# A change to a kernel

A Trainium2 kernel in raw Bass. Each change is traced through the code before it is run; then its result is given, and at the end why.

## The inputs

The reference program's inputs, by name, type and shape:

~~~text
dense_ctx: float32 [2048, 16]
ids: int32 [2048, 27]
tbl_0: float32 [12500, 128]
tbl_1: float32 [1250, 128]
tbl_2: float32 [1250, 128]
tbl_3: float32 [12500, 128]
tbl_4: float32 [12500, 128]
tbl_5: float32 [1250, 128]
tbl_6: float32 [1250, 128]
tbl_7: float32 [1000, 128]
tbl_8: float32 [1000, 128]
tbl_9: float32 [12500, 128]
tbl_10: float32 [125000, 128]
tbl_11: float32 [1250, 128]
tbl_12: float32 [12500, 128]
tbl_13: float32 [12500, 128]
tbl_14: float32 [12500, 128]
tbl_15: float32 [12500, 128]
tbl_16: float32 [1000, 128]
tbl_17: float32 [1000, 128]
tbl_18: float32 [1000, 128]
tbl_19: float32 [1000, 128]
tbl_20: float32 [1250, 128]
tbl_21: float32 [1000, 128]
tbl_22: float32 [1000, 128]
tbl_23: float32 [1250, 128]
tbl_24: float32 [1000, 128]
tbl_25: float32 [1250, 128]
tbl_26: float32 [1000, 128]
W_top1: float32 [367, 512]
b_top1: float32 [512]
W_top2: float32 [512, 256]
b_top2: float32 [256]
W_top3: float32 [256, 1]
~~~

## The kernel

This version passes the check below. Lines that stand in the diff are not repeated here, as marked.

~~~python
import concourse.bass as bass
from concourse import mybir
from contextlib import ExitStack
VOCAB = [12500, 1250, 1250, 12500, 12500, 1250, 1250, 1000, 1000, 12500, 125000, 1250, 12500, 12500,
         12500, 12500, 1000, 1000, 1000, 1000, 1250, 1000, 1000, 1250, 1000, 1250, 1000]
F = len(VOCAB)
D = 128
SAMPLES = 2048
DENSE = 16
H1, H2 = 512, 256
P = 128
BLOCK = 256
# ... lines 13 to 28 stand in the diff
FILL = 16
GBANKS = BLOCK // (QUADS * FILL)
RING = (F - 1) // 2
WRAPPED = F + RING
ZCHUNKS = 3
AROWS = F // ZCHUNKS
ZROWS = AROWS * RING
DROWS = [0, 5, 11]
DFROM = [0, 0, 5]
# ... lines 38 to 51 stand in the diff
    with ctx:
        def sb(name, shape, dt):
            return ctx.enter_context(nc.sbuf_tensor(name, shape, dt))
        def pb(name):
            return ctx.enter_context(nc.psum_tensor(name, [P, 512], f32))
        def sem(name):
# ... lines 58 to 104 stand in the diff
        picked_copied = sem("picked_copied")
        turned = sem("turned")
        turned_copied = sem("turned_copied")
# ... lines 108 to 165 stand in the diff
                sp.dma_start(rows[:, F:WRAPPED], gram[:, 0:RING]).then_inc(gram_stored, 16)
# ... lines 167 to 181 stand in the diff
            sp.wait_ge(y_stored, 16)
        @block.gpsimd
        def _(pool):
            pool.iota(row_int[:], pattern=[[1, CHUNKS]], base=0, channel_multiplier=CHUNKS)\
                .then_inc(rows_counted, 1)
            pool.memset(ident[:], 0.0).then_inc(ident_zeroed, 1)
            pool.wait_ge(ident_zeroed, 1)
            pool.affine_select(out=ident[:], in_=ident[:], compare_op=ALU.not_equal, fill=1.0, base=0,
                               pattern=[[-1, P]], channel_multiplier=1).then_inc(ident_made, 1)
            def step(b, p, u):
                pool.wait_ge(idx_in[p], (u + 1) * 16)
                pool.sem_inc(gathers_begun, 1)
                for h in range(HALVES):
                    for g in range(NG):
                        pool.indirect_dma_start(
                            emb[:, p, h, g], None, tables[GATHERED[g]],
                            bass.IndirectOffsetOnAxis(idx[:, p, h, g:g + 1], 0),
                        ).then_inc(gathered[p][h][g // GROUP], 16)
# ... lines 200 to 409 stand in the diff
    import concourse.bacc as _bacc
    from concourse import mybir as _mybir
    from concourse.bass_utils import run_bass_kernel_spmd as _run
    nc = _bacc.Bacc("TRN2", target_bir_lowering=False, num_devices=1)
    given = {n: _np.asarray(a) for n, a in inputs.items()}
# ... lines 415 to 421 stand in the diff
        "w1_dense": given["W_top1"][F * (F - 1) // 2:],
        "b1": given["b_top1"], "w2": given["W_top2"], "b2": given["b_top2"], "w3": given["W_top3"],
    }
    laid |= {f"tbl_{f}": given[f"tbl_{f}"] for f in range(F)}
    arrays, ap = {}, {}
    for name, a in laid.items():
        a = _np.ascontiguousarray(a)
        arrays[f"in_{name}"] = a
        ap[name] = nc.dram_tensor(f"in_{name}", a.shape, _mybir.dt.from_np(a.dtype), kind="ExternalInput").ap()
    out = nc.dram_tensor("out_y", (P, BLOCKS * HALVES), _mybir.dt.float32, kind="ExternalOutput").ap()
    dlrm_tower(nc, ap["ids_g"], ap["ids_p"], [ap[f"tbl_{f}"] for f in range(F)], ap["dense_t"],
               ap["w1_pairs"], ap["w1_dense"], ap["b1"], ap["w2"], ap["b2"], ap["w3"], out)
    y = _run(nc, [arrays], core_ids=[0]).results[0]["out_y"]
    y = y.reshape(QUADS // HALVES, HALVES, HSPAN, BLOCKS, HALVES).transpose(3, 1, 4, 0, 2)
    return _np.ascontiguousarray(y.reshape(SAMPLES, 1))
~~~

## The check

Each version is built for the chip and then run in the instruction-level simulator with its race detector on. The run must end, and the outputs must be finite and agree with the reference within bounds. A version can fail by a data race, a semaphore race, a deadlock, NaN or inf, wrong values, a read of memory that it has not written, or a refusal by the build. The simulator fills memory that was never written with NaN and refuses most reads of bytes that still belong to an earlier tile. The race detector takes semaphore waits and drains, with what follows from them, as order. Queue order serves between TensorE's matmuls and transposes, except in the row-tile case below; on another engine it does not order a compute instruction's write after an earlier compute instruction's read, whatever the distance. It also counts as data races, when nothing orders them, two engines on one PSUM bank and 32-partition quadrant, reads included; two matmuls from different row tiles of one tiling mode into one bank and quadrant; and two Pool instructions in which different Q7 cores both read or both write the same 16 partitions, the cores being counted from each operand's start partition. A wait on an engine's compute instruction covers its earlier compute instructions. Most reads of SBUF or PSUM bytes last written under another tensor's name are refused, padding included.

## Change 1, to the kernel above

~~~diff
--- before.py
+++ after.py
@@ -13,16 +13,17 @@
 BLOCKS = SAMPLES // BLOCK
 HALVES = BLOCK // P
 CHUNKS = 8
-PICKED = [f for f in range(F) if VOCAB[f] == 1000][:7]
+PICKED = [f for f in range(F) if VOCAB[f] == 1000][:9]
 GATHERED = [f for f in range(F) if f not in PICKED]
 ROWS = 1000 // CHUNKS
 PLACES = GATHERED + PICKED
 NG, NP = len(GATHERED), len(PICKED)
-PARTS = 3
-GROUP = 4
+ROWS_T = F + NP
+GROUP = 3
 GROUPS = NG // GROUP
 TBANKS = HALVES * GROUPS
 PBANKS = (NP + 1) // 2
+ONEHOTS = 4
 QUADS = 4
 SPAN = BLOCK // QUADS
 HSPAN = P // QUADS
@@ -38,14 +39,18 @@
 N1, N2 = H1 // P, H2 // P
 def pair_rows():
     rows = []
-    for a in range(F):
+    for c in range(ZCHUNKS):
         for k in range(1, RING + 1):
-            i, j = PLACES[a], PLACES[(a + k) % F]
-            i, j = max(i, j), min(i, j)
-            rows.append(i * (i - 1) // 2 + j)
+            for a in range(c * AROWS, (c + 1) * AROWS):
+                i, j = PLACES[a], PLACES[(a + k) % F]
+                i, j = max(i, j), min(i, j)
+                rows.append(i * (i - 1) // 2 + j)
     return rows
+def row_of(place, p):
+    return NP + place if p else F - 1 - place
 def dlrm_tower(nc, ids_g, ids_p, tables, dense_t, w1_pairs, w1_dense, b1, w2, b2, w3, out):
-    f32, bf16, i32, f16 = mybir.dt.float32, mybir.dt.bfloat16, mybir.dt.int32, mybir.dt.float16
+    f32, f32r = mybir.dt.float32, mybir.dt.float32r
+    i32, f16 = mybir.dt.int32, mybir.dt.float16
     ALU = mybir.AluOpType
     ACT = mybir.ActivationFunctionType
     ctx = ExitStack()
@@ -58,47 +63,51 @@
             return ctx.enter_context(nc.semaphore(name))
         idx = sb("idx", [P, 2, HALVES, NG], i32)
         emb = sb("emb", [P, 2, HALVES, NG, D], f32)
-        emb_t = sb("emb_t", [P, 2, F, BLOCK], f32)
-        parts = sb("parts", [ROWS, NP, PARTS, CHUNKS, D], bf16)
-        stage = sb("stage", [ROWS, 2, CHUNKS * D], f32)
-        rest = sb("rest", [ROWS, CHUNKS * D], f32)
-        ids_wide = sb("ids_wide", [ROWS, NP, BLOCK], i32)
-        ids_half = sb("ids_half", [ROWS, NP, BLOCK], f16)
+        emb_t = sb("emb_t", [P, ROWS_T, BLOCK], f32)
+        parts = sb("parts", [ROWS, NP, 2, CHUNKS, D], f32r)
+        ids_wide = sb("ids_wide", [ROWS, 2, 2 * BLOCK], i32)
+        ids_half = sb("ids_half", [ROWS, 2, 2 * BLOCK], f16)
         row_int = sb("row_int", [P, CHUNKS], i32)
         row_no = sb("row_no", [P, CHUNKS], f32)
-        onehot = sb("onehot", [ROWS, 4, 2, 2 * BLOCK], bf16)
+        onehot = sb("onehot", [ROWS, ONEHOTS, 2 * BLOCK], f32r)
         ident = sb("ident", [P, P], f32)
         gram = sb("gram", [P, F, SPAN], f32)
-        z = sb("z", [P, 2, ZCHUNKS, BLOCK], f32)
-        w1_sb = sb("w1_sb", [P, ZCHUNKS, H1], f32)
-        w2_sb = sb("w2_sb", [P, N1, H2], f32)
+        z = sb("z", [P, ZCHUNKS, BLOCK], f32)
+        z_parts = sb("z_parts", [P, 2, ZCHUNKS, BLOCK], f32r)
+        w1_parts = sb("w1_parts", [P, 2, ZCHUNKS, H1], f32r)
+        w2_parts = sb("w2_parts", [P, 2, N1, H2], f32r)
         w3_sb = sb("w3_sb", [P, N2], f32)
         b1_sb = sb("b1_sb", [P, N1], f32)
         b2_sb = sb("b2_sb", [P, N2], f32)
-        hid1 = sb("hid1", [P, N1, BLOCK], f32)
-        hid2 = sb("hid2", [P, N2, BLOCK], f32)
+        hid = sb("hid", [P, 2, BLOCK], f32)
+        hid1_parts = sb("hid1_parts", [P, 2, N1, BLOCK], f32r)
         y_sb = sb("y_sb", [P, BLOCKS, HALVES], f32)
+        stage = emb_t[0:ROWS, NP:F].rearrange("p f s -> p (f s)")
+        STAGES = (F - NP) * BLOCK // (CHUNKS * D)
+        w1_stage = emb_t[:, F:ROWS_T].rearrange("p f s -> p (f s)")
+        w2_stage = gram[:].rearrange("p f s -> p (f s)")
         gram_dram = nc.dram_tensor("gram_dram", (2, QUADS, 32, WRAPPED, SPAN), f32, kind="Internal").ap()
         p_turn = [pb(f"p_turn{i}") for i in range(2)]
         p_pick = [pb(f"p_pick{i}") for i in range(2)]
         p_gram = [pb(f"p_gram{i}") for i in range(2)]
         p_mlp = [pb(f"p_mlp{i}") for i in range(2)]
-        table_in = [sem(f"table_in{i}") for i in range(2)]
+        table_in = [sem(f"table_in{i}") for i in range(STAGES)]
         weights_in = sem("weights_in")
         idx_in = [sem(f"idx_in{i}") for i in range(2)]
-        wide_in = sem("wide_in")
+        wide_in = [sem(f"wide_in{i}") for i in range(2)]
         gathers_begun = sem("gathers_begun")
         gathered = [[[sem(f"gathered{p}{h}{g}") for g in range(GROUPS)] for h in range(HALVES)]
                     for p in range(2)]
+        z_in = sem("z_in")
         ident_zeroed = sem("ident_zeroed")
         ident_made = sem("ident_made")
         rows_counted = sem("rows_counted")
         rows_known = sem("rows_known")
         gram_zeroed = sem("gram_zeroed")
-        part_high = sem("part_high")
-        part_rest = sem("part_rest")
-        part_mid = sem("part_mid")
+        table_high = sem("table_high")
         table_split = sem("table_split")
+        weight_high = sem("weight_high")
+        weight_split = sem("weight_split")
         ids_halved = sem("ids_halved")
         onehot_made = sem("onehot_made")
         onehot_used = sem("onehot_used")
@@ -108,58 +117,89 @@
         gram_done = sem("gram_done")
         gram_copied = sem("gram_copied")
         gram_stored = sem("gram_stored")
-        z_in = [sem(f"z_in{i}") for i in range(2)]
+        z_high = sem("z_high")
+        z_split = sem("z_split")
         sum1_done = sem("sum1_done")
-        hid1_ready = sem("hid1_ready")
+        hid1_out = sem("hid1_out")
+        hid1_high = sem("hid1_high")
+        hid1_split = sem("hid1_split")
         sum2_done = sem("sum2_done")
-        hid2_ready = sem("hid2_ready")
+        hid2_out = sem("hid2_out")
         y_done = sem("y_done")
         y_copied = sem("y_copied")
         y_stored = sem("y_stored")
         WEIGHT_LOADS = ZCHUNKS + 2 + 4
+        WEIGHT_PIECES = ZCHUNKS + 1
         Z_LOADS = ZCHUNKS * QUADS + 2
+        ZK = [ZROWS + d for d in DROWS]
+        def before(b, p, u):
+            return b - 1, 1 - p, (u + p - 1)
+        def after(b, p, u):
+            return b + 1, 1 - p, (u + p)
+        def embeddings(p, place, n, sample, samples):
+            step = row_of(1, p) - row_of(0, p)
+            return bass.AP(emb_t, row_of(place, p) * BLOCK + sample,
+                           [[ROWS_T * BLOCK, P], [step * BLOCK, n]] + ([[1, samples]] if samples > 1 else []))
+        def is_(b, n):
+            return isinstance(b, int) and b == n
         def blocks(eng, step):
             step(0, 0, 0)
             with eng.Fori(0, BLOCKS // 2 - 1) as i:
                 step(i * 2 + 1, 1, i)
                 step(i * 2 + 2, 0, i + 1)
             step(BLOCKS - 1, 1, BLOCKS // 2 - 1)
+        def tables_of(w):
+            return range(2 * w, min(2 * w + 2, NP))
         block = ctx.enter_context(nc.Block())
         @block.sync
         def _(sp):
             def load_idx(b, p):
                 sp.dma_start(idx[:, p], ids_g[bass.ds(b, 1)].rearrange("o p h g -> (o p) h g"))\
                     .then_inc(idx_in[p], 16)
-            def load_wide(b):
-                sp.dma_start(ids_wide[:], ids_p[bass.ds(b, 1)].rearrange("o n s -> o (n s)")
-                             .broadcast_to([ROWS, NP * BLOCK]))\
-                    .then_inc(wide_in, 16)
+            def load_wide(b, p, w):
+                n = len(tables_of(w))
+                sp.dma_start(ids_wide[:, (p + w) % 2, 0:n * BLOCK],
+                             ids_p[bass.ds(b, 1), 2 * w:2 * w + n].rearrange("o n s -> o (n s)")
+                             .broadcast_to([ROWS, n * BLOCK])).then_inc(wide_in[(p + w) % 2], 16)
+            def load_table(n):
+                if n >= STAGES:
+                    sp.wait_ge(table_split, n - STAGES + 1)
+                sp.dma_start(stage[:, n % STAGES * CHUNKS * D:(n % STAGES + 1) * CHUNKS * D],
+                             tables[PICKED[n]].rearrange("(p c) d -> p (c d)", c=CHUNKS))\
+                    .then_inc(table_in[n % STAGES], 16)
             load_idx(0, 0)
-            load_wide(0)
-            for n in range(NP):
-                if n >= 2:
-                    sp.wait_ge(part_high, n - 1)
-                    sp.wait_ge(part_rest, n - 1)
-                sp.dma_start(stage[:, n % 2], tables[PICKED[n]].rearrange("(p c) d -> p (c d)", c=CHUNKS))\
-                    .then_inc(table_in[n % 2], 16)
+            for w in range(PBANKS):
+                if w >= 2:
+                    sp.wait_ge(ids_halved, w - 1)
+                load_wide(0, 0, w)
+                for n in tables_of(w):
+                    load_table(n)
             for c in range(ZCHUNKS):
-                sp.dma_start(w1_sb[0:ZROWS, c], w1_pairs[c * ZROWS:(c + 1) * ZROWS, :]).then_inc(weights_in, 16)
+                sp.dma_start(w1_stage[0:ZROWS, c * H1:(c + 1) * H1], w1_pairs[c * ZROWS:(c + 1) * ZROWS, :])\
+                    .then_inc(weights_in, 16)
                 if DROWS[c]:
-                    sp.dma_start(w1_sb[ZROWS:ZROWS + DROWS[c], c], w1_dense[DFROM[c]:DFROM[c] + DROWS[c], :])\
-                        .then_inc(weights_in, 16)
-            sp.dma_start(w2_sb[:], w2.rearrange("(k p) n -> p k n", p=P)).then_inc(weights_in, 16)
+                    sp.dma_start(w1_stage[ZROWS:ZK[c], c * H1:(c + 1) * H1],
+                                 w1_dense[DFROM[c]:DFROM[c] + DROWS[c], :]).then_inc(weights_in, 16)
+            sp.dma_start(w2_stage[:, 0:N1 * H2].rearrange("p (k n) -> p k n", k=N1),
+                         w2.rearrange("(k p) n -> p k n", p=P)).then_inc(weights_in, 16)
             with nc.allow_non_contiguous_dma(reason="small vectors, one value per partition"):
                 sp.dma_start(w3_sb[:], w3.rearrange("(k p) o -> p (k o)", p=P)).then_inc(weights_in, 16)
                 sp.dma_start(b1_sb[:], b1.rearrange("(k p) -> p k", p=P)).then_inc(weights_in, 16)
                 sp.dma_start(b2_sb[:], b2.rearrange("(k p) -> p k", p=P)).then_inc(weights_in, 16)
+            for w in range(2):
+                sp.wait_ge(ids_halved, PBANKS + w - 1)
+                load_wide(1, 1, w)
             def step(b, p, u):
-                last = isinstance(b, int) and b == BLOCKS - 1
-                if not last:
-                    if not isinstance(b, int):
+                if not is_(b, BLOCKS - 1):
+                    if not is_(b, 0):
                         sp.wait_ge(turned, b * TBANKS)
                     load_idx(b + 1, 1 - p)
-                    sp.wait_ge(ids_halved, b + 1)
-                    load_wide(b + 1)
+                    for w in range(2, PBANKS + 2):
+                        sp.wait_ge(ids_halved, (b + 1) * PBANKS + (w - 1))
+                        if w < PBANKS:
+                            load_wide(b + 1, 1 - p, w)
+                        else:
+                            load_wide(b + 2, p, w - PBANKS)
                 sp.wait_ge(gram_copied, (b + 1) * GBANKS)
                 rows = gram_dram[p].rearrange("q a b s -> (q a) b s")
                 sp.dma_start(rows[:, 0:F], gram[:]).then_inc(gram_stored, 16)
@@ -167,15 +207,17 @@
                 sp.wait_ge(gram_stored, (b + 1) * 32)
                 for c in range(ZCHUNKS):
                     for q in range(QUADS):
+                        a = c * AROWS
+                        at = a if p else F - 1 - a
+                        step = WRAPPED if p else -WRAPPED
                         pairs = bass.AP(gram_dram.tensor,
-                                        ((p * QUADS + q) * 32 + c * AROWS) * WRAPPED * SPAN
-                                        + (c * AROWS + 1) * SPAN,
-                                        [[(WRAPPED + 1) * SPAN, AROWS], [SPAN, RING], [1, SPAN]])
-                        sp.dma_start(z[0:ZROWS, p, c, q * SPAN:(q + 1) * SPAN], pairs).then_inc(z_in[p], 16)
+                                        (((p * QUADS + q) * 32 + at) * WRAPPED + a + 1) * SPAN,
+                                        [[SPAN, RING], [(step + 1) * SPAN, AROWS], [1, SPAN]])
+                        sp.dma_start(z[0:ZROWS, c, q * SPAN:(q + 1) * SPAN], pairs).then_inc(z_in, 16)
                     if DROWS[c]:
-                        sp.dma_start(z[ZROWS:ZROWS + DROWS[c], p, c],
+                        sp.dma_start(z[ZROWS:ZK[c], c],
                                      dense_t[DFROM[c]:DFROM[c] + DROWS[c], bass.ds(b, 1), :]
-                                     .rearrange("d o s -> d (o s)")).then_inc(z_in[p], 16)
+                                     .rearrange("d o s -> d (o s)")).then_inc(z_in, 16)
             blocks(sp, step)
             sp.wait_ge(y_copied, BLOCKS + 1)
             sp.dma_start(out, y_sb[:].rearrange("p b h -> p (b h)")).then_inc(y_stored, 16)
@@ -200,210 +242,280 @@
             blocks(pool, step)
         @block.tensor
         def _(pe):
-            def turn(b, p, u):
-                for h in range(HALVES):
-                    for g in range(GROUPS):
-                        r = h * GROUPS + g
-                        pe.wait_ge(gathered[p][h][g], (u + 1) * (16 * GROUP))
-                        if not (isinstance(b, int) and b == 0 and r < 2):
-                            pe.wait_ge(turned_copied, b * TBANKS + (r - 1))
-                        for k in range(GROUP):
-                            last = pe.transpose(p_turn[r % 2][:, k * P:(k + 1) * P],
-                                                emb[:, p, h, g * GROUP + k], ident[:])
-                        last.then_inc(turned, 1)
-            def grams(b, p):
-                pe.wait_ge(turned_copied, (b + 1) * TBANKS)
-                pe.wait_ge(picked_copied, (b + 1) * PBANKS)
-                for v in range(GBANKS):
-                    h, from_ = v // (HSPAN // FILL), v % (HSPAN // FILL) * FILL
-                    if not (isinstance(b, int) and b == 0 and v < 2):
+            def turn(b, p, u, h):
+                for g in range(GROUPS):
+                    r = h * GROUPS + g
+                    pe.wait_ge(gathered[p][h][g], (u + 1) * (16 * GROUP))
+                    if not (is_(b, 0) and r < 2):
+                        pe.wait_ge(turned_copied, b * TBANKS + (r - 1))
+                    for k in range(GROUP):
+                        last = pe.transpose(p_turn[r % 2][:, k * P:(k + 1) * P],
+                                            emb[:, p, h, g * GROUP + k], ident[:])
+                    last.then_inc(turned, 1)
+            def grams(b, p, h):
+                pe.wait_ge(turned_copied, b * TBANKS + (h + 1) * GROUPS)
+                if h == 0:
+                    pe.wait_ge(picked_copied, (b + 1) * PBANKS)
+                for part in range(HSPAN // FILL):
+                    v = h * (HSPAN // FILL) + part
+                    if not (is_(b, 0) and v < 2):
                         pe.wait_ge(gram_copied, b * GBANKS + (v - 1))
                     for k in range(FILL):
                         for q in range(QUADS):
-                            s = h * P + q * HSPAN + from_ + k
-                            e = emb_t[:, p, :, s]
+                            s = h * P + q * HSPAN + part * FILL + k
+                            e = emb_t[:, 0 if p == 0 else NP:F if p == 0 else ROWS_T, s]
                             last = pe.matmul(p_gram[v % 2][32 * q:32 * q + F, k * F:(k + 1) * F],
                                              e, e, start=True, stop=True)
                     last.then_inc(gram_done, 1)
-            def pick(b, w, ints):
-                pair = range(2 * w, min(2 * w + 2, NP))
-                if ints:
-                    pe.wait_ge(table_split, pair[-1] + 1)
-                if not (ints and w < 2):
+            def pick(b, p, u, w):
+                if is_(b, 0):
+                    pe.wait_ge(table_split, tables_of(w)[-1] + 1)
+                if not (is_(b, 0) and w < 2):
                     pe.wait_ge(picked_copied, b * PBANKS + (w - 1))
-                for k in range(4):
-                    pe.wait_ge(onehot_made, b * (4 * PBANKS) + (4 * w + k + 1))
-                    for c in range(2):
-                        for n in pair:
-                            cols = slice((n % 2) * BLOCK, (n % 2 + 1) * BLOCK)
-                            for part in range(PARTS):
-                                first = k == 0 and c == 0 and part == 0
-                                last = pe.matmul(p_pick[w % 2][:, cols], parts[:, n, part, 2 * k + c],
-                                                 onehot[:, k, c, cols], start=first and n == pair[0],
-                                                 stop=k == 3 and c == 1 and part == PARTS - 1,
-                                                 skip_group_check=True)
-                    if k < 3:
-                        last.then_inc(onehot_used, 1)
-                last.then_inc(onehot_used, 1)
+                for c in range(CHUNKS):
+                    pe.wait_ge(onehot_made, b * (CHUNKS * PBANKS) + (CHUNKS * w + c + 1))
+                    for n in tables_of(w):
+                        cols = slice(n % 2 * BLOCK, (n % 2 + 1) * BLOCK)
+                        for part in range(2):
+                            last = pe.matmul(p_pick[(p + w) % 2][:, cols], parts[:, n, part, c],
+                                             onehot[:, c % ONEHOTS, cols],
+                                             start=c == 0 and part == 0 and n % 2 == 0,
+                                             stop=c == CHUNKS - 1 and part == 1, skip_group_check=True)
+                    last.then_inc(onehot_used, 1)
             def layer1(b, p, u):
-                pe.wait_ge(z_in[p], (u + 1) * (16 * Z_LOADS))
+                pe.wait_ge(z_split, (b + 1) * ZCHUNKS)
                 for n in range(N1):
-                    if n < 2:
+                    if n == 0:
                         pe.wait_ge(y_copied, b + 1)
-                    else:
-                        pe.wait_ge(hid1_ready, b * N1 + (n - 1))
+                    elif n >= 2:
+                        pe.wait_ge(hid1_out, b * N1 + (n - 1))
                     for c in range(ZCHUNKS):
-                        k = ZROWS + DROWS[c]
-                        last = pe.matmul(p_mlp[n % 2][:, 0:BLOCK], w1_sb[0:k, c, n * P:(n + 1) * P],
-                                         z[0:k, p, c], start=c == 0, stop=c == ZCHUNKS - 1)
+                        for wp, zp in ((0, 0), (0, 1), (1, 0)):
+                            last = pe.matmul(p_mlp[n % 2][:, 0:BLOCK],
+                                             w1_parts[0:ZK[c], wp, c, n * P:(n + 1) * P],
+                                             z_parts[0:ZK[c], zp, c], start=c == 0 and wp == zp == 0,
+                                             stop=c == ZCHUNKS - 1 and wp == 1)
                     last.then_inc(sum1_done, 1)
             def layer2(b):
-                pe.wait_ge(hid1_ready, (b + 1) * N1)
+                pe.wait_ge(hid1_split, (b + 1) * N1)
                 for m in range(N2):
                     for n in range(N1):
-                        last = pe.matmul(p_mlp[m][:, 0:BLOCK], w2_sb[:, n, m * P:(m + 1) * P],
-                                         hid1[:, n], start=n == 0, stop=n == N1 - 1)
+                        for wp, hp in ((0, 0), (0, 1), (1, 0)):
+                            last = pe.matmul(p_mlp[m][:, 0:BLOCK], w2_parts[:, wp, n, m * P:(m + 1) * P],
+                                             hid1_parts[:, hp, n], start=n == 0 and wp == hp == 0,
+                                             stop=n == N1 - 1 and wp == 1)
                     last.then_inc(sum2_done, 1)
             def layer3(b):
-                pe.wait_ge(hid2_ready, (b + 1) * N2)
+                pe.wait_ge(hid2_out, (b + 1) * N2)
                 for s in range(HALVES):
                     for m in range(N2):
-                        last = pe.matmul(p_mlp[0][:, s:s + 1], hid2[:, m, s * P:(s + 1) * P],
+                        last = pe.matmul(p_mlp[0][:, s:s + 1], hid[:, m, s * P:(s + 1) * P],
                                          w3_sb[:, m:m + 1], start=m == 0, stop=m == N2 - 1)
                 last.then_inc(y_done, 1)
             def step(b, p, u):
-                whole = isinstance(b, int)
-                turn(b, p, u)
-                grams(b, p)
-                later = not (whole and b == 0)
-                more = not (whole and b == BLOCKS - 1)
-                before = u - 1 + p if not whole else (b - 1) // 2
-                if later:
-                    layer1(b - 1, 1 - p, before)
-                if more:
-                    pick(b + 1, 0, False)
-                    pick(b + 1, 1, False)
-                if later:
-                    layer2(b - 1)
-                if more:
-                    pick(b + 1, 2, False)
-                    pick(b + 1, 3, False)
-                if later:
-                    layer3(b - 1)
+                nxt, old = after(b, p, u), before(b, p, u)
+                more, has_old = not is_(b, BLOCKS - 1), not is_(b, 0)
+                turn(b, p, u, 0)
+                grams(b, p, 0)
+                if more:
+                    pick(*nxt, 0)
+                if has_old:
+                    layer1(*old)
+                if more:
+                    pick(*nxt, 1)
+                if has_old:
+                    layer2(old[0])
+                if more:
+                    pick(*nxt, 2)
+                if has_old:
+                    layer3(old[0])
+                if more:
+                    pick(*nxt, 3)
+                turn(b, p, u, 1)
+                if more:
+                    pick(*nxt, 4)
+                grams(b, p, 1)
             pe.wait_ge(ident_made, 1)
             pe.wait_ge(gram_zeroed, 1)
             for w in range(PBANKS):
-                pick(0, w, True)
-            pe.wait_ge(weights_in, 16 * WEIGHT_LOADS)
+                pick(0, 0, 0, w)
+            pe.wait_ge(weight_split, WEIGHT_PIECES)
             blocks(pe, step)
-            layer1(BLOCKS - 1, 1, BLOCKS // 2 - 1)
+            layer1(BLOCKS - 1, 1, 0)
             layer2(BLOCKS - 1)
             layer3(BLOCKS - 1)
         @block.scalar
         def _(act):
-            def high(n):
-                act.wait_ge(table_in[n % 2], 16 * (n // 2 + 1))
-                act.activation(parts[:, n, 0].rearrange("p c d -> p (c d)"), stage[:, n % 2], ACT.Copy)\
-                    .then_inc(part_high, 1)
-            def mid(n):
-                act.wait_ge(part_rest, n + 1)
-                act.activation(parts[:, n, 1].rearrange("p c d -> p (c d)"), rest[:], ACT.Copy)\
-                    .then_inc(part_mid, 1)
-            for n in range(NP):
-                high(n)
-                mid(n)
+            def halve_ids(b, p, u, w):
+                cols = slice(0, len(tables_of(w)) * BLOCK)
+                s = (p + w) % 2
+                act.wait_ge(wide_in[s], u * (16 * PBANKS) + 16 * ((PBANKS * p + w) // 2 + 1))
+                act.activation(ids_half[:, s, cols], ids_wide[:, s, cols], ACT.Copy).then_inc(ids_halved, 1)
+            def copy_picked(b, p, w):
+                n = tables_of(w)
+                act.wait_ge(onehot_used, b * (CHUNKS * PBANKS) + CHUNKS * (w + 1))
+                act.activation(embeddings(p, NG + n[0], len(n), 0, BLOCK),
+                               p_pick[(p + w) % 2][:, 0:len(n) * BLOCK].rearrange("p (n s) -> p n s", s=BLOCK),
+                               ACT.Copy).then_inc(picked_copied, 1)
+            def copy_turned(b, p, h):
+                for g in range(GROUPS):
+                    r = h * GROUPS + g
+                    act.wait_ge(turned, b * TBANKS + (r + 1))
+                    act.activation(embeddings(p, g * GROUP, GROUP, h * P, P),
+                                   p_turn[r % 2][:, 0:GROUP * P].rearrange("p (k s) -> p k s", k=GROUP),
+                                   ACT.Copy).then_inc(turned_copied, 1)
+            def copy_gram(b, p, h):
+                for part in range(HSPAN // FILL):
+                    v = h * (HSPAN // FILL) + part
+                    act.wait_ge(gram_done, b * GBANKS + (v + 1))
+                    if v == 0 and not is_(b, 0):
+                        act.wait_ge(gram_stored, b * 32)
+                    columns = bass.AP(gram, (0 if p else F - 1) * SPAN + v * FILL,
+                                      [[F * SPAN, P], [SPAN if p else -SPAN, F], [1, FILL]])
+                    act.activation(columns, p_gram[v % 2][:, 0:FILL * F].rearrange("p (k f) -> p f k", f=F),
+                                   ACT.Copy)\
+                        .then_inc(gram_copied, 1)
+            def high_of_z(b):
+                act.wait_ge(z_in, (b + 1) * (16 * Z_LOADS))
+                for c in range(ZCHUNKS):
+                    act.activation(z_parts[0:ZK[c], 0, c], z[0:ZK[c], c], ACT.Copy).then_inc(z_high, 1)
             def layer1_out(b):
                 for n in range(N1):
                     act.wait_ge(sum1_done, b * N1 + (n + 1))
-                    act.activation(hid1[:, n], p_mlp[n % 2][:, 0:BLOCK], ACT.Relu, bias=b1_sb[:, n:n + 1])\
-                        .then_inc(hid1_ready, 1)
+                    if n >= 2:
+                        act.wait_ge(hid1_split, b * N1 + (n - 1))
+                    act.activation(hid[:, n % 2], p_mlp[n % 2][:, 0:BLOCK], ACT.Relu, bias=b1_sb[:, n:n + 1])\
+                        .then_inc(hid1_out, 1)
+                    act.wait_ge(hid1_out, b * N1 + (n + 1))
+                    act.activation(hid1_parts[:, 0, n], hid[:, n % 2], ACT.Copy).then_inc(hid1_high, 1)
             def layer2_out(b):
                 for m in range(N2):
                     act.wait_ge(sum2_done, b * N2 + (m + 1))
-                    act.activation(hid2[:, m], p_mlp[m][:, 0:BLOCK], ACT.Relu, bias=b2_sb[:, m:m + 1])\
-                        .then_inc(hid2_ready, 1)
+                    act.activation(hid[:, m], p_mlp[m][:, 0:BLOCK], ACT.Relu, bias=b2_sb[:, m:m + 1])\
+                        .then_inc(hid2_out, 1)
+            for w in range(PBANKS):
+                for n in tables_of(w):
+                    act.wait_ge(table_in[n % STAGES], 16 * (n // STAGES + 1))
+                    act.activation(parts[:, n, 0].rearrange("p c d -> p (c d)"),
+                                   stage[:, n % STAGES * CHUNKS * D:(n % STAGES + 1) * CHUNKS * D], ACT.Copy)\
+                        .then_inc(table_high, 1)
+                    if n == 2 * w:
+                        if w >= 2:
+                            copy_picked(0, 0, w - 2)
+                        halve_ids(0, 0, 0, w)
+            act.wait_ge(weights_in, 16 * WEIGHT_LOADS)
+            for c in range(ZCHUNKS):
+                act.activation(w1_parts[0:ZK[c], 0, c], w1_stage[0:ZK[c], c * H1:(c + 1) * H1], ACT.Copy)\
+                    .then_inc(weight_high, 1)
+            act.activation(w2_parts[:, 0].rearrange("p k n -> p (k n)"), w2_stage[:, 0:N1 * H2], ACT.Copy)\
+                .then_inc(weight_high, 1)
+            for w in range(PBANKS - 2, PBANKS):
+                copy_picked(0, 0, w)
+            act.wait_ge(table_split, NP)
+            act.wait_ge(weight_split, WEIGHT_PIECES)
             def step(b, p, u):
-                whole = isinstance(b, int)
-                for h in range(HALVES):
-                    for g in range(GROUPS):
-                        r = h * GROUPS + g
-                        act.wait_ge(turned, b * TBANKS + (r + 1))
-                        act.activation(emb_t[:, p, g * GROUP:(g + 1) * GROUP, h * P:(h + 1) * P],
-                                       p_turn[r % 2][:].rearrange("p (k s) -> p k s", k=GROUP), ACT.Copy)\
-                            .then_inc(turned_copied, 1)
-                for v in range(GBANKS):
-                    h, from_ = v // (HSPAN // FILL), v % (HSPAN // FILL) * FILL
-                    act.wait_ge(gram_done, b * GBANKS + (v + 1))
-                    if v == 0 and not (whole and b == 0):
-                        act.wait_ge(gram_stored, b * 32)
-                    at = h * HSPAN + from_
-                    act.activation(gram[:, :, at:at + FILL],
-                                   p_gram[v % 2][:, 0:FILL * F].rearrange("p (k f) -> p f k", f=F), ACT.Copy)\
-                        .then_inc(gram_copied, 1)
-                if not (whole and b == 0):
-                    layer1_out(b - 1)
-                    layer2_out(b - 1)
-            act.wait_ge(weights_in, 16 * WEIGHT_LOADS)
+                nxt, old = after(b, p, u), before(b, p, u)
+                more, has_old = not is_(b, BLOCKS - 1), not is_(b, 0)
+                if more:
+                    halve_ids(*nxt, 0)
+                    halve_ids(*nxt, 1)
+                copy_turned(b, p, 0)
+                copy_gram(b, p, 0)
+                if has_old:
+                    high_of_z(old[0])
+                if more:
+                    copy_picked(nxt[0], nxt[1], 0)
+                    halve_ids(*nxt, 2)
+                if has_old:
+                    layer1_out(old[0])
+                if more:
+                    copy_picked(nxt[0], nxt[1], 1)
+                    halve_ids(*nxt, 3)
+                if has_old:
+                    layer2_out(old[0])
+                if more:
+                    copy_picked(nxt[0], nxt[1], 2)
+                    halve_ids(*nxt, 4)
+                    copy_picked(nxt[0], nxt[1], 3)
+                copy_turned(b, p, 1)
+                if more:
+                    copy_picked(nxt[0], nxt[1], 4)
+                copy_gram(b, p, 1)
             blocks(act, step)
+            high_of_z(BLOCKS - 1)
             layer1_out(BLOCKS - 1)
             layer2_out(BLOCKS - 1)
         @block.vector
         def _(dve):
+            def make(b, p, w, chunks):
+                cols = slice(0, len(tables_of(w)) * BLOCK)
+                if chunks[0] == 0:
+                    dve.wait_ge(ids_halved, b * PBANKS + (w + 1))
+                for c in chunks:
+                    if not (is_(b, 0) and w == 0 and c < ONEHOTS):
+                        dve.wait_ge(onehot_used, b * (CHUNKS * PBANKS) + (CHUNKS * w + c - ONEHOTS + 1))
+                    dve.tensor_scalar(onehot[:, c % ONEHOTS, cols], ids_half[:, (p + w) % 2, cols],
+                                      row_no[0:ROWS, c:c + 1], None, ALU.is_equal).then_inc(onehot_made, 1)
+            early, late = range(0, ONEHOTS), range(ONEHOTS, CHUNKS)
+            def low_of_z(b):
+                dve.wait_ge(z_high, (b + 1) * ZCHUNKS)
+                for c in range(ZCHUNKS):
+                    dve.tensor_tensor(z_parts[0:ZK[c], 1, c], z[0:ZK[c], c],
+                                      z_parts[0:ZK[c], 0, c].bitcast(f32), ALU.subtract).then_inc(z_split, 1)
+            def low_of_hid1(b):
+                for n in range(N1):
+                    dve.wait_ge(hid1_high, b * N1 + (n + 1))
+                    dve.tensor_tensor(hid1_parts[:, 1, n], hid[:, n % 2], hid1_parts[:, 0, n].bitcast(f32),
+                                      ALU.subtract).then_inc(hid1_split, 1)
+            def copy_y(b):
+                dve.wait_ge(y_done, b + 1)
+                dve.tensor_copy(y_sb[:, bass.ds(b, 1)].rearrange("p o h -> p (o h)"),
+                                p_mlp[0][:, 0:HALVES]).then_inc(y_copied, 1)
             dve.memset(y_sb[:], 0.0).then_inc(y_copied, 1)
             dve.memset(p_gram[0][:], 0.0)
             dve.memset(p_gram[1][:], 0.0).then_inc(gram_zeroed, 1)
             dve.wait_ge(rows_counted, 1)
             dve.tensor_copy(row_no[:], row_int[:]).then_inc(rows_known, 1)
             dve.wait_ge(rows_known, 1)
-            for n in range(NP):
-                dve.wait_ge(part_high, n + 1)
-                if n >= 1:
-                    dve.wait_ge(table_split, n)
-                dve.tensor_tensor(rest[:], stage[:, n % 2], parts[:, n, 0].rearrange("p c d -> p (c d)"),
-                                  ALU.subtract).then_inc(part_rest, 1)
-                dve.wait_ge(part_mid, n + 1)
-                dve.tensor_tensor(parts[:, n, 2].rearrange("p c d -> p (c d)"), rest[:],
-                                  parts[:, n, 1].rearrange("p c d -> p (c d)"),
-                                  ALU.subtract).then_inc(table_split, 1)
-            def narrow(b):
-                dve.wait_ge(wide_in, (b + 1) * 16)
-                dve.tensor_copy(ids_half[:], ids_wide[:]).then_inc(ids_halved, 1)
-                dve.wait_ge(ids_halved, b + 1)
-            def make(b, w):
-                have = min(2, NP - 2 * w)
-                for k in range(4):
-                    if not (isinstance(b, int) and b == 0 and w == 0):
-                        dve.wait_ge(onehot_used, b * (4 * PBANKS) + (4 * w + k - 3))
-                    for c in range(2):
-                        last = dve.tensor_scalar(
-                            onehot[:, k, c, 0:have * BLOCK],
-                            ids_half[:, 2 * w:2 * w + have].rearrange("p n s -> p (n s)"),
-                            row_no[0:ROWS, 2 * k + c:2 * k + c + 1], None, ALU.is_equal)
-                    last.then_inc(onehot_made, 1)
-            def copy_picked(b, p, w):
-                have = min(2, NP - 2 * w)
-                dve.wait_ge(onehot_used, b * (4 * PBANKS) + 4 * (w + 1))
-                dve.tensor_copy(emb_t[:, p, NG + 2 * w:NG + 2 * w + have].rearrange("p n s -> p (n s)"),
-                                p_pick[w % 2][:, 0:have * BLOCK]).then_inc(picked_copied, 1)
-            def look_up(b, p):
-                narrow(b)
-                for w in range(PBANKS):
-                    make(b, w)
-                    if w >= 1:
-                        copy_picked(b, p, w - 1)
-                copy_picked(b, p, PBANKS - 1)
-            def copy_y(b):
-                dve.wait_ge(y_done, b + 1)
-                dve.tensor_copy(y_sb[:, bass.ds(b, 1)].rearrange("p o h -> p (o h)"),
-                                p_mlp[0][:, 0:HALVES]).then_inc(y_copied, 1)
+            for w in range(PBANKS):
+                for n in tables_of(w):
+                    dve.wait_ge(table_high, n + 1)
+                    dve.tensor_tensor(parts[:, n, 1].rearrange("p c d -> p (c d)"),
+                                      stage[:, n % STAGES * CHUNKS * D:(n % STAGES + 1) * CHUNKS * D],
+                                      parts[:, n, 0].rearrange("p c d -> p (c d)").bitcast(f32),
+                                      ALU.subtract).then_inc(table_split, 1)
+                make(0, 0, w, range(CHUNKS))
+            dve.wait_ge(weight_high, WEIGHT_PIECES)
+            for c in range(ZCHUNKS):
+                dve.tensor_tensor(w1_parts[0:ZK[c], 1, c], w1_stage[0:ZK[c], c * H1:(c + 1) * H1],
+                                  w1_parts[0:ZK[c], 0, c].bitcast(f32), ALU.subtract).then_inc(weight_split, 1)
+            dve.tensor_tensor(w2_parts[:, 1].rearrange("p k n -> p (k n)"), w2_stage[:, 0:N1 * H2],
+                              w2_parts[:, 0].rearrange("p k n -> p (k n)").bitcast(f32),
+                              ALU.subtract).then_inc(weight_split, 1)
             def step(b, p, u):
-                whole = isinstance(b, int)
-                if not (whole and b == BLOCKS - 1):
-                    look_up(b + 1, 1 - p)
-                if not (whole and b == 0):
-                    copy_y(b - 1)
-            look_up(0, 0)
+                (n, np_, _), old = after(b, p, u), before(b, p, u)
+                more, has_old = not is_(b, BLOCKS - 1), not is_(b, 0)
+                if more:
+                    make(n, np_, 0, early)
+                if has_old:
+                    low_of_z(old[0])
+                if more:
+                    make(n, np_, 0, late)
+                    make(n, np_, 1, early)
+                if has_old:
+                    low_of_hid1(old[0])
+                if more:
+                    make(n, np_, 1, late)
+                    make(n, np_, 2, range(CHUNKS))
+                    make(n, np_, 3, early)
+                if has_old:
+                    copy_y(old[0])
+                if more:
+                    make(n, np_, 3, late)
+                    make(n, np_, 4, range(CHUNKS))
             blocks(dve, step)
+            low_of_z(BLOCKS - 1)
+            low_of_hid1(BLOCKS - 1)
             copy_y(BLOCKS - 1)
 def kernel(**inputs):
     import numpy as _np
@@ -415,7 +527,8 @@
     ids = given["ids"]
     laid = {
         "ids_g": ids[:, GATHERED].reshape(BLOCKS, HALVES, P, NG).transpose(0, 2, 1, 3),
-        "ids_p": ids[:, PICKED].reshape(BLOCKS, BLOCK, NP).transpose(0, 2, 1),
+        "ids_p": _np.concatenate([ids[:, PICKED], _np.zeros((BLOCK, NP), ids.dtype)])
+        .reshape(BLOCKS + 1, BLOCK, NP).transpose(0, 2, 1),
         "dense_t": given["dense_ctx"].reshape(BLOCKS, HALVES, QUADS, HSPAN, DENSE)
         .transpose(4, 0, 2, 1, 3).reshape(DENSE, BLOCKS, BLOCK),
         "w1_pairs": given["W_top1"][pair_rows()],
~~~

### Trace

1. Hunks, in order.
   - Constants: NP 9, NG 18, GROUP 3, GROUPS 6, TBANKS 12, PBANKS 5, ONEHOTS 4, ROWS_T 36.
   - `pair_rows` is now ordered c, k, a. `row_of` is added.
   - Buffers: `emb_t` has one set of 36 rows. `parts`, `onehot`, `z_parts`, `w1_parts`, `w2_parts` and `hid1_parts` are f32r. `z` and `hid` are single. `stage`, `w1_stage` and `w2_stage` are views of `emb_t` and `gram`.
   - Semaphores for the splits are added, and `wide_in` becomes two.
   - SP streams ids in pieces. PE, ACT and DVE are interleaved anew. `ids_p` gains a ninth, zero block.

2. Space, in bytes per partition:
   - idx 288, emb 36864, emb_t 36864, parts 73728: 147744.
   - ids_wide 4096, ids_half 2048, row_int and row_no 64, onehot 8192, ident 512: 162656.
   - gram 6912, z 3072, z_parts 6144, w1_parts 12288, w2_parts 8192: 199264.
   - small vectors 32, hid 2048, hid1_parts 8192, y_sb 64: 209600.
   
   The usable space is about 208 KiB, so about 3,200 bytes remain. PSUM holds eight single-bank tensors.

3. Do the two parities of `emb_t` collide? Place f lies in row 26-f for p=0 and 9+f for p=1. Picked places 18..26 take rows 8..0 or 27..35. Gathered places share rows 9..26. During block b, `copy_picked` of b+1 writes only the nine rows that `grams(b)` does not read. Older readers `grams(b-1, 1)` precede `pick(b+1, 0)` on PE, and ACT waits `onehot_used`. `copy_turned(b, h)` waits `turned`, incremented after `grams(b-1, 1)`. Disjoint or ordered.

4. Startup aliases. `stage` is rows 9..24 of partitions 0..124, in four slots. `load_table(4)` waits `table_split` 1, which follows `table_high` 1, so both readers of slot 0 are done. Startup `copy_picked` writes rows 0..8 only. `w1_stage` needs 1536 of 2304 elements and `w2_stage` needs 1024 of 1728. ACT executes `wait_ge(table_split, NP)` and `wait_ge(weight_split, WEIGHT_PIECES)` before any `copy_turned`, `copy_gram` or picked copy of block 1. All views keep their tensor's name.

5. Ids. Piece number g=5b+w uses slot g%2. The load waits `ids_halved >= g-1`: 4 and 5 for pieces 5 and 6, then 6 for piece 7. ACT's value is 80u+16((5p+w)//2+1), which equals 16(g//2+1): g=7 gives 64 on slot 1, and g=35 (b=7, u=3) gives 288. Only one load per semaphore is in flight.
   
   Can `halve_ids` overwrite `ids_half` while DVE reads it? It has no direct DVE wait. Before piece 2 stands `copy_picked` 0, whose `onehot_used` follows PE's wait on `onehot_made`. Pieces 3 and 4 stand behind copies 1 and 2. Pieces 0 and 1 of the next block stand behind copies 3 and 4 of the block before. Those copies close it. At b=6 SP loads pieces 0 and 1 of block 8, which the padded `ids_p` contains, under waits of 39 and 40, both reached.

6. One-hots and picks. Chunk index j=8g+c reuses slot c%4 after `onehot_used >= j-3`, which includes chunk j-4. Bank (p+w)%2 has the parity of g, and `picked_copied >= g-1` frees it. Start is set only on the even table's first matmul. The odd table's columns then have clear bits and are overwritten, as the Trainium skill's PSUM page states for two groups in one bank. Table 8 is even, so the single-table bank is started too.

7. `z` is single. SP writes block b's z after `gram_copied >= 4(b+1)`. ACT issued `high_of_z(b-1)` before that, and `layer1_out(b-1)` waited `sum1_done`, which follows PE's `z_split` wait. DVE's reads are therefore covered as well. `z_parts` is rewritten only after `layer1_out` of the old block. `z_in` cannot receive the next block's 14 loads before ACT passes its wait, since `gram_copied` comes later in ACT's step.

8. Values of z. For p=0 the gram partition of place a is 26-a, and the negative column AP restores place order in the free dimension. The start at=26-a with step (-40+1)*64 follows a upward. p=1 uses (40+1)*64. The highest column is 26+13=39 of 40. Dimensions [13, 9, 64] match the k, a order of `pair_rows`. K is 117, 122 and 128; the dense rows sum to 16.

9. `hid` serves both layers. For n=2, `hid1_split >= 4b+1` covers DVE's read and, through `hid1_high`, ACT's own read. `layer2_out` waits `sum2_done`, which follows all four splits. The next block's n=0 waits `sum1_done`, after `layer3` on PE. ACT's read of `hid` waits `hid1_out`. For `p_mlp[1]`, n=1 has no direct wait: the former reader signalled `hid2_out`, which `layer3` awaited. `p_mlp[0]` waits `y_copied`.

10. Does startup lock? Piece 0: ACT converts tables 0 and 1 and halves piece 0; DVE splits both, makes four chunks, and PE's pick 0 frees the rest. Table 4 needs split 1; ACT's copy 0 after table 4 needs pick 0, which needs split 2 only. Pick 4 needs three copies, all issued before ACT's weight conversion, and the weight loads wait for nothing later. It moves.

11. Does a middle step lock, say b=3? PE turns half 0, does grams half 0, then pick 0. DVE's late chunks stand behind `low_of_z`, which needs ACT after `copy_gram(…, 0)`: available. `layer1` needs `hid1_out`, after copy 0 and piece 2's halving. SP loads piece 2 after halving 0. `low_of_hid1` stands behind chunks 0..3 of pick 1, which need pick 0 used and piece 1 halved. `copy_y` stands after chunks 0..3 of pick 3, while PE's `layer3` precedes pick 3. `turn(…, 1)` r=7 needs ACT past copy 3, and pick 3 is earlier on PE. Pick 4 needs copy 2. The last step drops picks on all three engines alike. No cycle appears.

12. Gathers. Nothing in Pool's step waits for `emb[:, p]`. `load_idx(b+1)` waits `turned >= 12b`, so block b-1 is fully turned before `idx_in` releases Pool. `gathered` counts 48 per group, three gathers each, matching GROUP.

13. Operands. Both sides of each split matmul are f32r, DVE takes two SBUF inputs starting in quadrant 0, and ids up to 999 are exact in f16. High plus low with three products keeps most fp32 accuracy. The Trainium skill does not say how f32r rounds. The negative free steps stay within their tensors.

14. Weighing: no fault was reached. The riskiest access is `halve_ids` overwriting `ids_half`, closed by the preceding `copy_picked` wait on `onehot_used`. Residual risk lies in builder rules for f32r and hand-built APs, and in the tight space. The forecast is that it passes.

Verdict before the run: it passes the check (chance of passing: 80 in 100).

### Result

The version failed with a semaphore race.

~~~text
SemaphoreRace: The program ends on core 0 but no engine of the core is ordered after these semaphore increments. Wait for each on core 0 before the program ends (a plain Pool drain also waits for Pool's own DMAs):
  semaphore $107 wide_in0: SP (I-255) (incremented it to 336)
  semaphore $108 wide_in1: SP (I-263) (incremented it to 336)
~~~

## Trying a fix

The message names two increments to 336, one of `wide_in0` and one of `wide_in1`, that no engine is ordered after at the program's end. SP's step for b=6 runs `load_wide(b + 2, p, w - PBANKS)` for w=5 and 6: pieces 40 and 41, of the padded block 8. That makes 42 pieces, 21 per slot, and 21 * 16 = 336. ACT halves only pieces 0 to 39, so its last wait on either semaphore asks for 320. That prefetch line, new in the change, set the fault off: the padding makes its reads legal but gives its completions no waiter. A repair can wait for 336 on both semaphores before the end. SP after `blocks(sp, step)` suits, because skipping the loads would need b=6 peeled from the `Fori`. Other printed loads have a consumer.

~~~diff
--- before.py
+++ after.py
@@ -220,4 +220,6 @@
                                      .rearrange("d o s -> d (o s)")).then_inc(z_in, 16)
             blocks(sp, step)
+            for s in range(2):
+                sp.wait_ge(wide_in[s], 16 * (BLOCKS * PBANKS + 2) // 2)
             sp.wait_ge(y_copied, BLOCKS + 1)
             sp.dma_start(out, y_sb[:].rearrange("p b h -> p (b h)")).then_inc(y_stored, 16)
~~~

The expression gives 16 * 42 // 2 = 336, the full total of each semaphore, so SP is ordered after both last loads. These were issued in step 6 and wait for nothing later, so no deadlock arises and no buffer is added. The end-of-program report lists only these two, which suggests that the rest of the run was ordered. The remaining risk is the comparison of values, above all the two-part f32r products, which this failure may have hidden. Chance of passing: 88 in 100.

The patched version passed the check.

The pass confirms that two waits cure the race and that values stay within bounds; the patched version was not run on a chip. They add no needless order. The useless block-8 loads and padding remain. The cause says that skipping these loads "would need `b=6` peeled"; that is false: SP could instead load pieces 0 and 1 of block b+1 early in step b, under its printed `is_(b, BLOCKS - 1)` test, giving up the earlier prefetch.

## Why change 1 failed

Before the change, `load_wide(b + 1)` stood under `if not last` and `narrow` waited for each load. SP's later waits on `y_copied` and `y_stored` are no substitute in the check: this version has both, and the two increments were still reported. No output depends on these bytes, and SP issues much later work, so harm on a chip is unlikely.

The trace in hindsight. Step 5 went wrong. It found that "at b=6 SP loads pieces 0 and 1 of block 8" and closed because `ids_p` contains that block and the waits of 39 and 40 are reached. That tested the address and the issue, and assumed that completion needed no consumer. The printed code showed otherwise: `if more:` removes `halve_ids` in ACT's last step, and the only wait on `wide_in` is inside `halve_ids`.

Setting 42 loads against 40 halvings would have given the fault. Step 5's remark that only one load per semaphore is in flight is true, but says nothing of the last one. Step 11's statement that the last step drops picks on all three engines was used only against deadlock, and the surplus loads that SP had already issued were not set against it.

Step 11 also has a harmless slip: `turn(…, 1)` at r=7 waits for `turned_copied` of 12b+6, which the half-0 copies already give, and it is r=8 that first needs ACT past copy 3. The byte total of 209600 and the wait values of step 5 recount correctly.

To carry over. When a change adds or moves DMAs, for instance a prefetch past the last trip into a padded source, compare each semaphore's final count with the highest value any engine waits for before the program ends. A wait on a later DMA of the same issuing engine need not stand in for it: here the wait on `y_stored` did not.
